# A change to a kernel

A Trainium2 kernel in raw Bass. Each change is traced through the code before it is run; then its result is given, and at the end why.

## The inputs

From the reference program:

~~~python
kernel_name = 'mk_gnn_resnorm_d2_gnn_r16_66db2a'
~~~

The reference program's inputs, by name, type and shape:

~~~text
x: float32 [3125, 256]
src: int32 [100000]
dst: int32 [100000]
edge_type_4: int32 [100000]
L0_gnn_W: float32 [256, 256]
L1_gnn_weights: float32 [4, 4, 256, 256]
L1_gnn_roots: float32 [4, 256, 256]
L1_gnn_biases: float32 [4, 256]
L1_gnn_ln_gamma: float32 [4, 256]
L1_gnn_ln_beta: float32 [4, 256]
~~~

## The kernel

This version passes the check below. Parts that the changes do not touch are left out, as marked.

~~~python
import concourse.bass as bass
from concourse import mybir
from contextlib import ExitStack
def build_program(nc, x, src, dst, etype, w0, weights, roots, biases, gammas, betas, out,
                  h0_table, h_table, inv_dram):
    f32, f16, i32 = mybir.dt.float32, mybir.dt.float16, mybir.dt.int32
    ALU = mybir.AluOpType
    ACT = mybir.ActivationFunctionType
    AXX = mybir.AxisListType.X
    N, D = x.shape
    E = src.shape[0]
    L, R = weights.shape[0], weights.shape[1]
    P = 128
    NW = -(-N // P)
    TAIL = N - (NW - 1) * P
    NPAD = NW * P
    KT = D // P
    EP = 125
    EC = E // EP
    assert EP * EC == E
    NT = (E + NW * (P - 1)) // P
    HALF = 13
    BODY = 2 * HALF
    NG = NT // BODY
    assert NG * BODY == NT
    MT = NT + HALF
    RING = HALF
# ... lines 28 to 40 stand in the diff
    with ctx:
        def sb(name, shape, dt=f32):
            return ctx.enter_context(nc.sbuf_tensor(name, shape, dt))
        def sem(name):
            return ctx.enter_context(nc.semaphore(name))
        ident = sb("ident", [P, P])
        ones = sb("ones", [P, P])
        before = sb("before", [EP, EP])
        iota = sb("iota", [P, R * P])
        iota16 = sb("iota16", [P, NT], f16)
        zeros16 = sb("zeros16", [P, 512], f16)
        g_src = sb("g_src", [P, NT], i32)
        g_rel = sb("g_rel", [P, NT], i32)
# ... lines 54 to 60 stand in the diff
        arena = sb("arena", [P, 12800 + 6400])
        X1 = arena[:, 0:NW * D]
        expo = arena[:, 6400:6400 + CD]
        acc = arena[:, 12800:12800 + NW * D]
        inv_b = arena[:, 0:R * NPAD]
# ... lines 66 to 68 left out
        found = sb("found", [P, 2, R, P], f16)
        w0_sb = sb("w0_sb", [P, KT, D])
        w_sb = sb("w_sb", [P, KT, R, D])
        root_sb = sb("root_sb", [P, KT, D])
# ... lines 73 to 79 stand in the diff
        gap = sb("gap", [P, NW])
        sd = sb("sd", [P, NW])
        rstd = sb("rstd", [P, NW])
        nmr = sb("nmr", [P, NW])
        x_win = sb("x_win", [P, D])
        neg_node = sb("neg_node", [P, MT])
        square = hout[:, :, :].rearrange("p a b -> p (a b)")[:, 0:HALF * P]
        at = [0]
        def tmp(cols, dt=f32):
            a = arena[0:EP, at[0]:at[0] + cols]
# ... lines 90 to 103 stand in the diff
                              .rearrange("p (b s n) -> p b s n", b=2, s=SB) for k in range(2))
        slot_a, slot_b = (cells[:, (4 + k) * batch:(5 + k) * batch]
                          .rearrange("p (s n) -> p s n", s=SB) for k in range(2))
        a_i = msg[:, 0:4, :].rearrange("p a b -> p (a b)")[:, 0:NT].bitcast(i32)
        b_i = msg[:, 4:8, :].rearrange("p a b -> p (a b)")[:, 0:NT].bitcast(i32)
        c_i = msg[:, 8:12, :].rearrange("p a b -> p (a b)")[:, 0:NT].bitcast(i32)
        tot = sb("tot", [P, NW])
# ... lines 111 to 113 left out
        t_start = sb("t_start", [P, NW])
        run0 = sb("run0", [P, NW])
        cnt = sb("cnt", [P, R * NW])
        inv = sb("inv", [P, R * NW])
        inv_t = sb("inv_t", [R * NW, P])
        deg = sb("deg", [P, NW])
        deg1 = sb("deg1", [P, NW])
        deg_s = sb("deg_s", [P, NW])
        banks = [ctx.enter_context(nc.psum_tensor(f"bank{i}", [P, 512], f32)) for i in range(8)]
# ... lines 123 to 129 stand in the diff
        s_w0 = sem("s_w0")
        s_w = sem("s_w")
        s_root = sem("s_root")
        s_gb = sem("s_gb")
        s_const = sem("s_const")
        s_pool = sem("s_pool")
        s_dve = sem("s_dve")
# ... lines 137 to 139 left out
        s_sort_mm = sem("s_sort_mm")
        s_sorted = sem("s_sorted")
        s_inv = sem("s_inv")
        s_inv_t = sem("s_inv_t")
        s_inv_s = sem("s_inv_s")
        s_inv_w = sem("s_inv_w")
        s_inv_b = sem("s_inv_b")
        s_deg = sem("s_deg")
        s_degs = sem("s_degs")
        s_dis = sem("s_dis")
        s_xpad = sem("s_xpad")
        s_tp = sem("s_tp")
        s_xt = sem("s_xt")
        s_hmm = sem("s_hmm")
        s_hev = sem("s_hev")
        s_hw = [sem(f"s_hw{j}") for j in range(CW)]
# ... lines 156 to 162 left out
        s_rstd = sem("s_rstd")
        s_norm = sem("s_norm")
        s_min = sem("s_min")
        s_exp = sem("s_exp")
        s_xr = sem("s_xr")
        s_apart = sem("s_apart")
        s_h0 = sem("s_h0")
        s_lane = sem("s_lane")
        s_ab = sem("s_ab")
        s_sq = sem("s_sq")
        s_xw = sem("s_xw")
        s_rt = sem("s_rt")
        s_rx = sem("s_rx")
# ... lines 176 to 181 stand in the diff
        ACC0 = NPS
        BUF = 2
        SORT0 = SU
        block = ctx.enter_context(nc.Block())
        def cols(tensor, start, n):
            return tensor[:, bass.ds(start, n)]
        def apart(eng):
            eng.sem_inc(s_apart, 1)
        @block.sync
        def _(sp):
            for lst, at_ in ((src, src_i), (dst, dst_i), (etype, typ_i)):
                sp.dma_start(at_, lst.rearrange("(p t) -> p t", p=EP)).then_inc(s_edges, 16)
# ... lines 194 to 196 left out
            sp.wait_ge(s_xpad, 1)
            sp.dma_start(xv[0:TAIL, NW - 1, :], x[(NW - 1) * P:N, :]).then_inc(s_x, 16)
            sp.dma_start(w0_sb[:, :, :], w0.rearrange("(k p) o -> p k o", p=P)).then_inc(s_w0, 16)
# ... lines 200 to 204 left out
            def load_root(l):
# ... lines 206 to 208 left out
                sp.dma_start(bias_sb[:, :], biases[bass.ds(l, 1), :]).then_inc(s_root, 16)
            def load_affine(l):
                for v, to in ((gammas, gamma_sb), (betas, beta_sb)):
                    sp.dma_start(to[:, :], v[bass.ds(l, 1), :].to_broadcast([P, D])
                                 ).then_inc(s_gb, 16)
# ... lines 214 to 224 stand in the diff
                with sp.Fori(0, NC) as c:
                    for j in range(CW):
                        if first:
                            sp.wait_ge(s_h0, c * CW + (j + 1))
                        else:
                            sp.wait_ge(s_hev, hq * NW + c * CW + (BUF + j + 1))
                        if first:
                            sp.dma_start(h0_view[bass.ds(c * CW + j, 1), :, :]
                                         .rearrange("w p o -> (w p) o"),
                                         hout[:, j, 0:D]).then_inc(s_hw[j], 16)
                        else:
                            sp.dma_start(h_view[bass.ds(c * CW + j, 1), :, :, :]
                                         .rearrange("w p r o -> (w p) r o"),
# ... lines 238 to 243 stand in the diff
                load_weights(q)
                sp.wait_ge(s_rm, q * NW)
                load_root(q)
                store_products(q + 1, False)
                sp.wait_ge(s_xr, (q + 1) * NC)
# ... lines 249 to 255 stand in the diff
            sp.dma_start(out[(NW - 1) * P:N, :], ov[0:TAIL, NW - 1, :]).then_inc(s_out, 16)
            sp.wait_ge(s_out, (NC + 1) * 16)
        @block.gpsimd
        def _(pool):
            pool.memset(X[:, (NW - 1) * D:NW * D], 0.0).then_inc(s_xpad, 1)
# ... lines 261 to 266 left out
            pool.memset(before[:, :], 1.0).then_inc(s_pool, 1)
            pool.memset(ident[:, :], 0.0).then_inc(s_pool, 1)
            pool.wait_ge(s_pool, 1)
            pool.affine_select(out=before[:, :], in_=before[:, :], compare_op=ALU.is_gt, fill=0.0,
                               base=0, pattern=[[1, EP]], channel_multiplier=-1)
            pool.wait_ge(s_pool, 2)
# ... lines 273 to 278 stand in the diff
                    apart(pool)
                    pool.memset(acc[:, c * CD:(c + 1) * CD], 0.0).then_inc(s_zero, 1)
            def gather(q, table):
                for j in range(CW):
                    pool.wait_ge(s_hw[j], (q + 1) * (16 * NC))
                apart(pool)
                with pool.Fori(0, NG) as g:
                    for k in range(BODY):
                        if k % HALF == 0:
                            pool.wait_ge(s_idx, q * (2 * NG) + g * 2 + (k // HALF + 1))
                        pool.wait_ge(s_mm, q * NT + g * BODY + (MM0 + k + 1 - RING))
# ... lines 290 to 298 left out
            zero_sums(L)
            gather(L, h_table)
        @block.tensor
# ... lines 302 to 330 stand in the diff
                    pe.wait_ge(s_x, 32)
# ... lines 332 to 345 stand in the diff
                        pe.wait_ge(s_xw, (q - 1) * NW + g + 1)
                        for h in range(KT):
                            tp = pe.transpose(root_t_ps[:, h * P:(h + 1) * P],
                                              x_win[:, h * P:(h + 1) * P], ident[:, :])
# ... lines 350 to 362 left out
                    pe.wait_ge(s_acc, q * NT + g * BODY + (ACC0 + k + 1 - lag))
                    pe.matmul(agg_ps[k % NPS][:, 0:D], emat[:, k, :], msg[:, k % RING, :],
                              start=True, stop=True).then_inc(s_mm, 1)
            def aggregate(q, root=True):
                pe.wait_ge(s_hev, q * NW + (BUF + NW))
# ... lines 368 to 381 left out
            pe.wait_ge(s_hev, BUF + NW)
            sums = [(sa_ps[0], HB), (sa_ps[1], HB), (sb_ps[0], HB), (sb_ps[1], HB),
                    (cnt_ps, R * NW)]
            for ps, n in sums:
                mm = pe.matmul(ps[:, 0:n], zeros16[0:EP, 0:P], zeros16[0:EP, 0:n],
                               start=True, stop=False)
            mm.then_inc(s_sort_mm, SORT0)
            with pe.Fori(0, EC // SU) as i:
                for k in range(SU):
                    b, m = divmod(k, SB)
                    pe.wait_ge(s_hot, i * SU + (k + 1))
                    pe.wait_ge(s_ab, i * SU + (k + 1))
# ... lines 394 to 398 left out
                    pe.matmul(cnt_ps[:, 0:R * NW], node_hot[:, b, m, :], rw_hot[:, b, m, :],
                              start=False, stop=False).then_inc(s_sort_mm, 1)
            for ps, n in sums:
                mm = pe.matmul(ps[:, 0:n], zeros16[0:EP, 0:P], zeros16[0:EP, 0:n],
                               start=False, stop=True)
# ... lines 404 to 410 stand in the diff
                aggregate(q)
                products(q + 1, False)
            aggregate(L)
        @block.scalar
        def _(act):
# ... lines 416 to 439 stand in the diff
                act.wait_ge(s_mm, q * NT + g * BODY + (MM0 - HALF + h * HALF))
                act.copy(idx[:, h * HALF:(h + 1) * HALF],
                         cols(table, g * BODY + h * HALF, HALF)).then_inc(s_idx, 1)
            def serve_messages(q):
                with act.Fori(0, NW) as g:
                    for h in range(2):
                        copy_row_numbers(q, g, h, g_rel)
                    act.copy(x_win[:, :], cols(X, g * D, D)).then_inc(s_xw, 1)
                    act.wait_ge(s_rt, (q - 1) * NW + g + 1)
                    act.copy(xt[:, 0, :], root_t_ps[:, 0:D]).then_inc(s_rx, 1)
# ... lines 450 to 465 left out
            def root_of_variance(q):
                act.wait_ge(s_stat, q + 1)
                act.activation(sd[:, :], sd[:, :], ACT.Sqrt).then_inc(s_sd, 1)
                act.wait_ge(s_rstd, q + 1)
            def normalise(c, to):
                for j in range(CW):
                    a = act.activation(cols(to, c * CD + j * D, D), cols(acc, c * CD + j * D, D),
                                       ACT.Identity, bias=cols(nmr, c * CW + j, 1),
                                       scale=cols(rstd, c * CW + j, 1))
                a.then_inc(s_norm, 1)
# ... lines 476 to 483 stand in the diff
                    if m == 0:
                        act.wait_ge(s_lane, i * 2 + (b + 1))
                    act.wait_ge(s_sort_mm, i * SU + (SORT0 + k + 1 - SB))
                    for slot, val in ((slot_a, val_a), (slot_b, val_b)):
                        a = act.activation(slot[:, m, :], lane_hot[:, b, m, :], ACT.Copy,
# ... lines 489 to 491 left out
            act.activation(deg_s[:, :], deg1[:, :], ACT.Sqrt).then_inc(s_degs, 1)
            act.wait_ge(s_dis, 1)
            def scale_rows(c, reused):
                for j in range(CW):
                    if reused:
                        act.wait_ge(s_hw[j], c * 16)
                    act.activation(hout[:, j, 0:D], cols(acc, c * CD + j * D, D), ACT.Copy,
                                   scale=cols(dis, c * CW + j, 1)).then_inc(s_h0, 1)
            scale_rows(0, False)
            with act.Fori(1, NC) as c:
# ... lines 502 to 507 stand in the diff
                    copy_row_numbers(0, g, h, g_src)
                    edge_matrices(g * BODY + (h + 1) * HALF, (1 - h) * HALF,
# ... lines 510 to 532 stand in the diff
            with act.Fori(1, NC) as c:
                normalise(c, acc)
# ... lines 535 to 541 stand in the diff
            steps = [0]
            def done(ins, more=0):
                steps[0] += 1
                ins.then_inc(s_dve, 1)
                dve.wait_ge(s_dve, more + steps[0])
            dve.sem_inc(s_ra, 1)
            dve.wait_ge(s_edges, 48)
# ... lines 549 to 557 stand in the diff
            done(dve.tensor_scalar(val_b, t1_i, 1.0, None, ALU.add))
# ... lines 559 to 572 stand in the diff
            done(dve.tensor_scalar(n_tiles_i[:, :], misc_ps[:, 64:64 + NW], float(P - 1), None,
                                   ALU.add))
            done(dve.tensor_scalar(n_tiles_i[:, :], n_tiles_i[:, :], 7, None,
                                   ALU.arith_shift_right))
            done(dve.tensor_copy(n_tiles[:, :], n_tiles_i[:, :]))
            done(dve.tensor_tensor_scan(t_end[:, :], ones[:, 0:NW], n_tiles[:, :], 0.0,
                                        ALU.mult, ALU.add))
            done(dve.tensor_tensor(t_start[:, :], t_end[:, :], n_tiles[:, :], ALU.subtract))
# ... lines 581 to 624 stand in the diff
            dve.reciprocal(inv[:, :], inv[:, :]).then_inc(s_inv, 1)
# ... lines 626 to 631 stand in the diff
                dve.tensor_scalar(b_i[:, half], sb_ps[b][:, 0:HB], -1.0, None, ALU.add)
                done(dve.tensor_scalar(c_i[:, half], sb_ps[b][:, 0:HB], -1.0, 0.0, ALU.add,
                                       ALU.max))
            done(dve.tensor_scalar(b_i, b_i, 3, None, ALU.arith_shift_right))
            done(dve.memset(node[:, NT:MT], -1.0))
            done(dve.memset(weight[:, NT:MT], 0.0))
            done(dve.tensor_copy(node[:, 0:NT], b_i))
            done(dve.tensor_scalar(neg_node[:, :], node[:, :], -1.0, None, ALU.mult))
            done(dve.tensor_scalar(c_i, c_i, 7, LOWBITS, ALU.bitwise_and,
                                   ALU.logical_shift_left))
            done(dve.tensor_scalar(b_i, a_i, 2, None, ALU.arith_shift_right))
            done(dve.tensor_tensor(g_src[:, :], b_i, c_i, ALU.bitwise_or))
# ... lines 644 to 664 stand in the diff
                if free is not None:
                    dve.wait_ge(s_mm, free)
                dve.tensor_scalar(emat[:, k % BODY, :], iota[:, 0:P], cols(node, t, 1),
                                  cols(weight, t, 1), ALU.is_equal, ALU.mult
# ... lines 669 to 671 left out
            def add_tiles(q, g, first, root):
                for h in range(2):
                    _, wins = nc.values_load_multi_w_load_instructions(
                        win_i[0:1, bass.ds(g * BODY + h * HALF, HALF)],
                        engines=[mybir.EngineType.DVE], min_val=0, max_val=NW - 1,
                        skip_runtime_bounds_check_because="a tile's window is below NW")
                    for i in range(HALF):
                        k = h * HALF + i
                        t = g * BODY + k
                        if first:
                            dve.scalar_tensor_tensor(
                                found[:, k % 2, :, :], key_v, cols(key, t, 1),
                                inv_v[:, :, bass.ds(wins[i], 1), :]
                                .rearrange("p r w d -> p r (w d)"),
                                ALU.is_equal, ALU.mult, accum_out=cols(weight, t, 1))
                        else:
                            edge_matrix(t + HALF, k + HALF,
                                        q * NT + g * BODY + (MM0 + k + HALF + 1 - BODY))
                        dve.wait_ge(s_mm, q * NT + g * BODY + (MM0 + k + 1))
                        dve.wait_ge(s_acc, q * NT + g * BODY + (ACC0 + k))
                        a = cols(acc, wins[i] * D, D)
                        dve.tensor_tensor(a, a, agg_ps[k % NPS][:, 0:D], ALU.add
                                          ).then_inc(s_acc, 1)
                        if root and k == 16:
                            dve.wait_ge(s_rm, (q - 1) * NW + g + 1)
                            dve.wait_ge(s_acc, q * NT + g * BODY + (ACC0 + k + 1))
                            a = cols(acc, g * D, D)
# ... lines 699 to 705 stand in the diff
                        add_tiles(q, g, True, False)
                else:
                    for k in range(HALF):
                        edge_matrix(k, k, None)
                    dve.wait_ge(s_zero, q * NC)
# ... lines 711 to 721 stand in the diff
                done(dve.tensor_scalar(mean[:, :], mean[:, :], 0.5, None, ALU.mult), more)
                done(dve.tensor_tensor(gap[:, :], mean_e, mean_o, ALU.subtract), more)
                done(dve.scalar_tensor_tensor(gap[:, :], gap[:, :], 0.25, gap[:, :],
                                              ALU.mult, ALU.mult), more)
                done(dve.tensor_tensor(sd[:, :], dev_e, dev_o, ALU.add), more)
                done(dve.scalar_tensor_tensor(sd[:, :], sd[:, :], 1.0 / D, gap[:, :],
                                              ALU.mult, ALU.add), more)
                dve.tensor_scalar(sd[:, :], sd[:, :], EPS, None, ALU.add).then_inc(s_stat, 1)
                dve.wait_ge(s_sd, q + 1)
                done(dve.reciprocal(rstd[:, :], sd[:, :]), more)
                dve.scalar_tensor_tensor(nmr[:, :], mean[:, :], -1.0, rstd[:, :],
# ... lines 733 to 759 stand in the diff
                n = steps[0]
                with dve.Fori(0, NC) as c:
                    steps[0] = n
                    m = c * 3 + more
                    y = cols(acc, c * CD, CD)
                    y3 = y.rearrange("p (w d) -> p w d", w=CW)
                    xc = cols(X, c * CD, CD)
                    dve.wait_ge(s_norm, q * NC + c + 1)
                    for v, op in ((gamma_sb, ALU.mult), (beta_sb, ALU.add)):
                        done(dve.tensor_tensor(y3, y3, v[:, :].rearrange("p (w d) -> p w d", w=1)
                                               .to_broadcast([P, CW, D]), op), m)
# ... lines 771 to 798 stand in the diff
    import numpy as _np
    import concourse.bacc as _bacc
# ... lines 801 to 815 left out
    inv_dram = nc.dram_tensor("inv_dram", (r * rows // 128, 128), f32, kind="Internal").ap()
# ... lines 817 to 819 left out
~~~

## The check

Each version is built for the chip and then run in the instruction-level simulator with its race detector on. The run must end, and the outputs must be finite and agree with the reference within bounds. A version can fail by a data race, a semaphore race, a deadlock, NaN or inf, wrong values, a read of memory that it has not written, or a refusal by the build. The simulator fills memory that was never written with NaN and refuses most reads of bytes that still belong to an earlier tile.

## Change 1, to the kernel above

~~~diff
--- before.py
+++ after.py
@@ -28,13 +28,15 @@
     NPS = 4
     SB = 8
     SU = 2 * SB
-    SR = 4
+    SR = 8
     HB = NT // 2
     assert HB * 2 == NT and HB <= 512 and EC % SU == 0
     CW = 5
     NC = NW // CW
+    SLOT = (0, 1, 0, 1, 2)
     CD = CW * D
     EPS = 1e-5
+    ACT_CHUNKS = 2
     LOWBITS = 9
     LOW = 1 << LOWBITS
     ctx = ExitStack()
@@ -54,7 +56,8 @@
         node = sb("node", [P, MT])
         key = sb("key", [P, NT])
         weight = sb("weight", [P, MT])
-        win_f = sb("win_f", [P, NT])
+        win_f = sb("win_f", [1, NT])
+        win_ge = sb("win_ge", [1, NT])
         win_i = sb("win_i", [1, NT], i32)
         dis = sb("dis", [P, NW])
         X = sb("X", [P, NW * D])
@@ -73,7 +76,7 @@
         bias_sb = sb("bias_sb", [1, D])
         gamma_sb = sb("gamma_sb", [P, D])
         beta_sb = sb("beta_sb", [P, D])
-        xt = sb("xt", [P, 2, D])
+        xt = sb("xt", [P, 3, D])
         hout = sb("hout", [P, CW, R * D])
         stats = sb("stats", [P, NW, 6])
         mean = sb("mean", [P, NW])
@@ -90,14 +93,19 @@
             at[0] += cols
             return a if dt is f32 else a.bitcast(dt)
         src_i, dst_i, typ_i = tmp(EC, i32), tmp(EC, i32), tmp(EC, i32)
-        hit = src_i.bitcast(f16)[:, 0:EC]
-        run, one_row = (v.bitcast(f32) for v in (dst_i, typ_i))
         t1_i, t2_i = tmp(EC, i32), tmp(EC, i32)
-        d_hi, d_lo, val_a, val_b, rel_win = tmp(EC // 2, f16), tmp(EC), tmp(EC), tmp(EC), tmp(EC)
-        pos, pos_hi, pos_lo = tmp(EC), tmp(EC), tmp(EC)
-        tile_hot = tmp(SR * NT // 2, f16).rearrange("p (s n) -> p s n", s=SR)
+        hits = (src_i.bitcast(f16)[:, 0:EC], src_i.bitcast(f16)[:, EC:2 * EC],
+                tmp(EC // 2, f16))
+        runs = (dst_i.bitcast(f32), t2_i.bitcast(f32), tmp(EC))
+        one_row = typ_i.bitcast(f32)
+        EX = EC + SB
+        d_hi, val_a, val_b, pos = tmp(EC // 2, f16), tmp(EC), tmp(EC), tmp(EC)
+        d_lo, rel_win, pos_hi, pos_lo = tmp(EX), tmp(EX), tmp(EC), tmp(EX)
         rw_hot = tmp(SU * R * NW // 2, f16).rearrange("p (b s n) -> p b s n", b=2, s=SB)
         assert at[0] <= 12800
+        tile_hot = (arena[0:EP, 0:SR * NT // 2].bitcast(f16)
+                    .rearrange("p (s n) -> p s n", s=SR))
+        assert SR * NT // 2 <= 5 * EC
         cells = emat[0:EP, :, :].rearrange("p a b -> p (a b)").bitcast(f16)
         batch = SB * P
         lane_hot, node_hot = (cells[:, k * 2 * batch:(k + 1) * 2 * batch]
@@ -123,7 +131,7 @@
         agg_ps = banks[0:NPS]
         xt_ps = banks[0:2]
         root_t_ps, root_ps = banks[6], banks[7]
-        rel_ps = [banks[4:6], banks[6:8]]
+        rel_ps = [banks[2:4], banks[4:6], banks[6:8]]
         sa_ps, sb_ps, cnt_ps, misc_ps, inv_ps = banks[0:2], banks[2:4], banks[4], banks[5], banks[6]
         s_edges = sem("s_edges")
         s_x = sem("s_x")
@@ -176,6 +184,14 @@
         s_rm = sem("s_rm")
         s_ra = sem("s_ra")
         s_zero = sem("s_zero")
+        s_pos0 = sem("s_pos0")
+        s_rank = sem("s_rank")
+        s_ranked = sem("s_ranked")
+        s_win = sem("s_win")
+        s_decoded = sem("s_decoded")
+        s_outn = sem("s_outn")
+        s_stats = sem("s_stats")
+        s_x1 = sem("s_x1")
         s_final = sem("s_final")
         s_out = sem("s_out")
         MM0 = BODY
@@ -214,11 +230,6 @@
             load_weights(0)
             load_root(0)
             load_affine(0)
-            sp.wait_ge(s_inv_s, 1)
-            sp.dma_start(inv_dram[:, :], inv_t[:, :]).then_inc(s_inv_w, 16)
-            sp.wait_ge(s_inv_w, 16)
-            sp.dma_start(inv_b, inv_dram.rearrange("(a r) d -> a (r d)", a=1)
-                         .to_broadcast([P, R * NPAD])).then_inc(s_inv_b, 16)
             h0_view = h0_table.rearrange("(w p) o -> w p o", p=P)
             h_view = h_table.rearrange("(r w p) o -> w p r o", r=R, p=P)
             def store_products(hq, first):
@@ -238,6 +249,11 @@
                                          hout[:, j, :].rearrange("p (r o) -> p r o", r=R)
                                          ).then_inc(s_hw[j], 16)
             store_products(0, True)
+            sp.wait_ge(s_inv_s, 1)
+            sp.dma_start(inv_dram[:, :], inv_t[:, :]).then_inc(s_inv_w, 16)
+            sp.wait_ge(s_inv_w, 16)
+            sp.dma_start(inv_b, inv_dram.rearrange("(a r) d -> a (r d)", a=1)
+                         .to_broadcast([P, R * NPAD])).then_inc(s_inv_b, 16)
             store_products(1, False)
             with sp.Fori(1, L) as q:
                 sp.wait_ge(s_hmm, q * NW + (BUF + NW))
@@ -249,7 +265,10 @@
                 load_affine(q)
             ov = acc.rearrange("p (w d) -> p w d", w=NW)
             for c in range(NC):
-                sp.wait_ge(s_norm, (L + 1) * NC + c + 1)
+                if c < ACT_CHUNKS:
+                    sp.wait_ge(s_norm, (L + 1) * NC + c + 1)
+                else:
+                    sp.wait_ge(s_outn, c - ACT_CHUNKS + 1)
                 w0_, w1 = c * CW, min((c + 1) * CW, NW - 1)
                 sp.dma_start(out[w0_ * P:w1 * P, :].rearrange("(w p) d -> p w d", p=P),
                              ov[:, w0_:w1, :]).then_inc(s_out, 16)
@@ -273,6 +292,24 @@
             pool.affine_select(out=ident[:, :], in_=ident[:, :], compare_op=ALU.not_equal,
                                fill=1.0, base=0, pattern=[[-1, P]], channel_multiplier=1
                                ).then_inc(s_const, 1)
+            pool.wait_ge(s_pos0, 1)
+            pool.sem_inc(s_ranked, BUF)
+            with pool.Fori(0, NW // CW) as i:
+                for j in range(CW):
+                    pool.wait_ge(s_rank, i * CW + (j + 2))
+                    pool.wait_ge(s_ranked, i * CW + (BUF + j))
+                    pool.tensor_tensor(pos, pos, runs[SLOT[j]], ALU.add).then_inc(s_ranked, 1)
+            steps = 2
+            pool.memset(win_f[:, :], -1.0).then_inc(s_pool, 1)
+            for w in range(NW):
+                pool.wait_ge(s_pool, w * 2 + (steps + 1))
+                pool.tensor_scalar(win_ge[:, :], iota16[0:1, :], t_start[0:1, w:w + 1],
+                                   None, ALU.is_ge).then_inc(s_pool, 1)
+                pool.wait_ge(s_pool, w * 2 + (steps + 2))
+                pool.tensor_tensor(win_f[:, :], win_f[:, :], win_ge[:, :], ALU.add
+                                   ).then_inc(s_pool, 1)
+            pool.wait_ge(s_pool, steps + 1 + 2 * NW)
+            pool.tensor_copy(win_i[:, :], win_f[:, :]).then_inc(s_win, 1)
             def zero_sums(q):
                 for c in range(NC):
                     pool.wait_ge(s_xr, (q - 1) * NC + (c + 1))
@@ -302,29 +339,31 @@
         def _(pe):
             pe.wait_ge(s_const, 1)
             pe.sem_inc(s_hmm, BUF)
-            def transpose_window(hq, c, j):
-                n = hq * NW + c * CW + j
-                pe.wait_ge(s_xt, n + (BUF if j == 0 else BUF - 1))
+            def transpose_window(hq, w, first):
+                c, j = divmod(w, CW)
+                if j == 0 and not first:
+                    pe.wait_ge(s_xr, (hq - 1) * NC + (c + 1))
+                pe.wait_ge(s_xt, hq * NW + (w + (BUF if j == 0 else BUF - 1)))
                 for k in range(KT):
                     tp = pe.transpose(xt_ps[j % 2][:, k * P:(k + 1) * P],
-                                      X[:, c * CD + j * D + k * P:c * CD + j * D + (k + 1) * P],
-                                      ident[:, :])
+                                      X[:, w * D + k * P:w * D + (k + 1) * P], ident[:, :])
                 tp.then_inc(s_tp, 1)
-            def multiply_window(hq, c, j, first):
-                n = hq * NW + c * CW + j
-                pe.wait_ge(s_xt, n + (BUF + 1))
-                pe.wait_ge(s_hev, n + (BUF if j == 0 else BUF - 1))
-                xk = [xt[:, j % 2, k * P:(k + 1) * P] for k in range(KT)]
+            def multiply_window(hq, w, first):
+                s = SLOT[w % CW]
+                pe.wait_ge(s_xt, hq * NW + (w + BUF + 1))
+                pe.wait_ge(s_hev, hq * NW + (w + BUF - 1))
+                xk = [xt[:, s, k * P:(k + 1) * P] for k in range(KT)]
                 if first:
                     for k in range(KT):
-                        mm = pe.matmul(rel_ps[j % 2][0][:, 0:D], xk[k], w0_sb[:, k, :],
+                        mm = pe.matmul(rel_ps[s][0][:, 0:D], xk[k], w0_sb[:, k, :],
                                        start=(k == 0), stop=(k == KT - 1))
                 else:
                     for h in range(2):
                         for k in range(KT):
-                            mm = pe.matmul(rel_ps[j % 2][h][:, :], xk[k],
-                                      w_sb[:, k, 2 * h:2 * h + 2, :].rearrange("p r o -> p (r o)"),
-                                      start=(k == 0), stop=(k == KT - 1))
+                            mm = pe.matmul(rel_ps[s][h][:, :], xk[k],
+                                           w_sb[:, k, 2 * h:2 * h + 2, :]
+                                           .rearrange("p r o -> p (r o)"),
+                                           start=(k == 0), stop=(k == KT - 1))
                 mm.then_inc(s_hmm, 1)
             def products(hq, first):
                 if first:
@@ -332,14 +371,11 @@
                     pe.wait_ge(s_w0, 16)
                 else:
                     pe.wait_ge(s_w, hq * (16 * KT))
-                for c in range(NC):
-                    if not first:
-                        pe.wait_ge(s_xr, (hq - 1) * NC + c + 1)
-                    transpose_window(hq, c, 0)
-                    for j in range(CW):
-                        if j + 1 < CW:
-                            transpose_window(hq, c, j + 1)
-                        multiply_window(hq, c, j, first)
+                transpose_window(hq, 0, first)
+                for w in range(NW):
+                    if w + 1 < NW:
+                        transpose_window(hq, w + 1, first)
+                    multiply_window(hq, w, first)
             def tile_products(q, g, root):
                 for k in range(BODY):
                     if root and k == 3:
@@ -404,7 +440,7 @@
             mm.then_inc(s_sorted, 1)
             pe.wait_ge(s_inv, 1)
             pe.transpose(inv_ps[0:R * NW, 0:P], inv[:, :], ident[:, :]).then_inc(s_inv_t, 1)
-            pe.wait_ge(s_dis, 1)
+            pe.wait_ge(s_decoded, 1)
             aggregate(0, False)
             products(1, False)
             with pe.Fori(1, L) as q:
@@ -416,24 +452,21 @@
             act.sem_inc(s_xt, BUF)
             act.sem_inc(s_hev, BUF)
             def copy_transpose(hq, c, j):
-                n = hq * NW + c * CW + j
-                act.wait_ge(s_tp, n + 1)
-                act.wait_ge(s_hmm, n + (BUF if j == 0 else BUF - 1))
-                act.copy(xt[:, j % 2, :], xt_ps[j % 2][:, 0:D]).then_inc(s_xt, 1)
+                act.wait_ge(s_tp, hq * NW + c * CW + (j + 1))
+                act.wait_ge(s_hmm, hq * NW + c * CW + (BUF + j - 1))
+                act.copy(xt[:, SLOT[j % CW], :], xt_ps[j % CW % 2][:, 0:D]).then_inc(s_xt, 1)
             def copy_products(hq, c, j, first):
-                n = hq * NW + c * CW + j
-                act.wait_ge(s_hmm, n + (BUF + 1))
+                ps = rel_ps[SLOT[j]]
+                act.wait_ge(s_hmm, hq * NW + c * CW + (BUF + j + 1))
                 if first:
-                    act.copy(cols(acc, c * CD + j * D, D), rel_ps[j % 2][0][:, 0:D]
-                             ).then_inc(s_hev, 1)
+                    act.copy(cols(acc, c * CD + j * D, D), ps[0][:, 0:D]).then_inc(s_hev, 1)
                 else:
                     act.wait_ge(s_hw[j], (hq * NC + c) * 16)
-                    act.copy(hout[:, j, 0:2 * D], rel_ps[j % 2][0][:, :])
-                    act.copy(hout[:, j, 2 * D:4 * D], rel_ps[j % 2][1][:, :]).then_inc(s_hev, 1)
-            def copy_chunk(hq, c, first=False):
-                copy_transpose(hq, c, 0)
+                    act.copy(hout[:, j, 0:2 * D], ps[0][:, :])
+                    act.copy(hout[:, j, 2 * D:4 * D], ps[1][:, :]).then_inc(s_hev, 1)
+            def copy_chunk(hq, c, first=False, last=False):
                 for j in range(CW):
-                    if j + 1 < CW:
+                    if not (last and j == CW - 1):
                         copy_transpose(hq, c, j + 1)
                     copy_products(hq, c, j, first)
             def copy_row_numbers(q, g, h, table):
@@ -476,8 +509,10 @@
             def exponentials(q, c):
                 act.wait_ge(s_min, (q - 1) * NC + c + 1)
                 act.activation(expo, expo, ACT.Exp).then_inc(s_exp, 1)
-            with act.Fori(0, NC) as c:
+            copy_transpose(0, 0, 0)
+            with act.Fori(0, NC - 1) as c:
                 copy_chunk(0, c, True)
+            copy_chunk(0, NC - 1, True, last=True)
             with act.Fori(0, EC // SU) as i:
                 for k in range(SU):
                     b, m = divmod(k, SB)
@@ -502,6 +537,7 @@
                 scale_rows(c, True)
             for j in range(CW):
                 act.wait_ge(s_hw[j], 16 * NC)
+            act.wait_ge(s_decoded, 1)
             edge_matrices(0, 0, 0, False)
             with act.Fori(0, NG) as g:
                 for h in range(2):
@@ -510,23 +546,27 @@
                                   g * 2 + (h + 1), True)
             root_of_variance(0)
             normalise(0, X)
-            with act.Fori(1, NC) as c:
+            normalise(1, X)
+            copy_transpose(1, 0, 0)
+            with act.Fori(2, NC) as c:
                 normalise(c, X)
-                copy_chunk(1, c - 1)
-            copy_chunk(1, NC - 1)
+                copy_chunk(1, c - 2)
+            copy_chunk(1, NC - 2)
+            copy_chunk(1, NC - 1, last=True)
             with act.Fori(1, L) as q:
                 serve_messages(q)
                 root_of_variance(q)
                 normalise(0, acc)
                 normalise(1, acc)
                 exponentials(q, 0)
+                copy_transpose(q + 1, 0, 0)
                 with act.Fori(2, NC) as c:
                     normalise(c, acc)
                     exponentials(q, c - 1)
                     copy_chunk(q + 1, c - 2)
                 exponentials(q, NC - 1)
                 copy_chunk(q + 1, NC - 2)
-                copy_chunk(q + 1, NC - 1)
+                copy_chunk(q + 1, NC - 1, last=True)
             serve_messages(L)
             root_of_variance(L)
             normalise(0, acc)
@@ -535,7 +575,7 @@
                 exponentials(L, c - 1)
             exponentials(L, NC - 1)
             root_of_variance(L + 1)
-            with act.Fori(0, NC) as c:
+            with act.Fori(0, ACT_CHUNKS) as c:
                 normalise(c, acc)
         @block.vector
         def _(dve):
@@ -549,9 +589,9 @@
             dve.wait_ge(s_const, 1)
             done(dve.tensor_scalar(t1_i, dst_i, 7, None, ALU.arith_shift_right))
             dve.tensor_copy(d_hi, t1_i)
-            done(dve.scalar_tensor_tensor(rel_win, typ_i, float(NW), t1_i, ALU.mult, ALU.add))
+            done(dve.scalar_tensor_tensor(rel_win[:, 0:EC], typ_i, float(NW), t1_i, ALU.mult, ALU.add))
             done(dve.tensor_scalar(t1_i, dst_i, P - 1, None, ALU.bitwise_and))
-            dve.tensor_copy(d_lo, t1_i)
+            dve.tensor_copy(d_lo[:, 0:EC], t1_i)
             done(dve.tensor_scalar(t1_i, t1_i, 3, None, ALU.logical_shift_left))
             done(dve.tensor_scalar(t2_i, src_i, LOWBITS, None, ALU.arith_shift_right))
             done(dve.tensor_tensor(t1_i, t1_i, t2_i, ALU.bitwise_or))
@@ -559,14 +599,20 @@
             done(dve.tensor_scalar(t2_i, src_i, LOW - 1, 2, ALU.bitwise_and,
                                    ALU.logical_shift_left))
             done(dve.tensor_tensor(t2_i, t2_i, typ_i, ALU.bitwise_or))
+            dve.memset(d_lo[:, EC:EX], 0.0)
+            dve.memset(rel_win[:, EC:EX], 0.0)
+            dve.memset(pos_lo[:, EC:EX], 0.0)
             done(dve.tensor_copy(val_a, t2_i))
             done(dve.memset(one_row, 1.0))
-            with dve.Fori(0, NW) as w:
-                c = dve.tensor_scalar(hit, d_hi, iota[0:EP, bass.ds(w, 1)], None,
-                                      ALU.is_equal, ALU.add, accum_out=tot[0:EP, bass.ds(w, 1)])
-                c.then_inc(s_dve, 1)
-                dve.wait_ge(s_dve, w + (steps[0] + 1))
+            with dve.Fori(0, NW // CW) as i:
+                for j in range(CW):
+                    w = i * CW + j
+                    dve.tensor_scalar(hits[j % 2], d_hi, iota[0:EP, bass.ds(w, 1)], None,
+                                      ALU.is_equal, ALU.add, accum_out=tot[0:EP, bass.ds(w, 1)]
+                                      ).then_inc(s_dve, 1)
+                    dve.wait_ge(s_dve, w + (steps[0]))
             steps[0] += NW
+            dve.wait_ge(s_dve, steps[0])
             done(dve.memset(pos, 0.0))
             dve.sem_inc(s_tot, 1)
             dve.wait_ge(s_base, 1)
@@ -581,44 +627,63 @@
             done(dve.scalar_tensor_tensor(run0[0:EP, :], t_start[0:EP, :], float(P),
                                           misc_ps[0:EP, 0:NW], ALU.mult, ALU.add))
             done(dve.tensor_scalar(run0[0:EP, :], run0[0:EP, :], -1.0, None, ALU.add))
-            n0 = steps[0]
-            with dve.Fori(0, NW) as w:
-                steps[0] = n0
-                m = w * 4
-                done(dve.tensor_scalar(hit, d_hi, iota[0:EP, bass.ds(w, 1)], None,
-                                       ALU.is_equal), m)
-                done(dve.tensor_tensor_scan(run, one_row, hit, run0[0:EP, bass.ds(w, 1)],
-                                            ALU.mult, ALU.add), m)
-                done(dve.tensor_tensor(run, run, hit, ALU.mult), m)
-                done(dve.tensor_tensor(pos, pos, run, ALU.add), m)
-            steps[0] = n0 + 4 * NW
+            dve.sem_inc(s_pos0, 1)
+            def hit_row(w, slot):
+                return dve.tensor_scalar(hits[slot], d_hi, iota[0:EP, bass.ds(w, 1)], None,
+                                         ALU.is_equal)
+            dve.sem_inc(s_rank, 1)
+            done(hit_row(0, 0))
+            with dve.Fori(0, NW // CW) as i:
+                before_body = i * (2 * CW) + steps[0]
+                for j in range(CW):
+                    w = i * CW + j
+                    run, hit = runs[SLOT[j]], hits[SLOT[j]]
+                    dve.wait_ge(s_ranked, w + (BUF - 1))
+                    dve.wait_ge(s_dve, before_body + 2 * j)
+                    dve.tensor_tensor_scan(run, one_row, hit, run0[0:EP, bass.ds(w, 1)],
+                                           ALU.mult, ALU.add).then_inc(s_dve, 1)
+                    dve.wait_ge(s_rank, w + 1)
+                    hit_row(w + 1, SLOT[(j + 1) % CW]).then_inc(s_dve, 1)
+                    dve.wait_ge(s_dve, before_body + (2 * j + 1))
+                    dve.tensor_tensor(run, run, hit, ALU.mult).then_inc(s_rank, 1)
+            steps[0] += 2 * NW
+            dve.wait_ge(s_ranked, BUF + NW)
             done(dve.tensor_copy(t1_i, pos))
             done(dve.tensor_scalar(t2_i, t1_i, 7, None, ALU.arith_shift_right))
             done(dve.tensor_copy(pos_hi, t2_i))
             done(dve.tensor_scalar(t2_i, t1_i, P - 1, None, ALU.bitwise_and))
-            done(dve.tensor_copy(pos_lo, t2_i))
+            done(dve.tensor_copy(pos_lo[:, 0:EC], t2_i))
             def spread(v, t, n):
                 return (v[:, bass.ds(t, SB)].rearrange("p (s n) -> p s n", n=1)
                         .to_broadcast([EP, SB, n]))
             def lanes(n):
                 return (iota16[0:EP, 0:n].rearrange("p (s n) -> p s n", s=1)
                         .to_broadcast([EP, SB, n]))
+            def lane_part(b, t):
+                dve.tensor_tensor(lane_hot[:, b, :, :], lanes(P), spread(pos_lo, t, P),
+                                  ALU.is_equal).then_inc(s_lane, 1)
+            def node_part(b, t):
+                dve.tensor_tensor(node_hot[:, b, :, :], lanes(P), spread(d_lo, t, P),
+                                  ALU.is_equal)
+            def window_part(b, t):
+                dve.tensor_tensor(rw_hot[:, b, :, :], lanes(R * NW),
+                                  spread(rel_win, t, R * NW), ALU.is_equal)
+            parts = {3: lane_part, 5: node_part, 6: window_part}
+            for part in parts.values():
+                part(0, 0)
             with dve.Fori(0, EC // SU) as i:
                 for b in range(2):
                     t = i * SU + b * SB
-                    dve.wait_ge(s_sort_mm, i * SU + (SORT0 + b * SB - SB))
-                    dve.tensor_tensor(lane_hot[:, b, :, :], lanes(P), spread(pos_lo, t, P),
-                                      ALU.is_equal).then_inc(s_lane, 1)
-                    dve.tensor_tensor(node_hot[:, b, :, :], lanes(P), spread(d_lo, t, P),
-                                      ALU.is_equal)
-                    dve.tensor_tensor(rw_hot[:, b, :, :], lanes(R * NW),
-                                      spread(rel_win, t, R * NW), ALU.is_equal)
                     for m in range(SB):
                         k = b * SB + m
                         dve.wait_ge(s_sort_mm, i * SU + (SORT0 + k + 1 - SR))
                         dve.tensor_scalar(tile_hot[:, k % SR, :], iota16[0:EP, :],
                                           pos_hi[:, bass.ds(t + m, 1)], None,
                                           ALU.is_equal).then_inc(s_hot, 1)
+                        if m == 3:
+                            dve.wait_ge(s_sort_mm, i * SU + (SORT0 + b * SB))
+                        if m in parts:
+                            parts[m](1 - b, t + SB)
             dve.wait_ge(s_sorted, 1)
             done(dve.tensor_copy(cnt[:, :], cnt_ps[:, 0:R * NW]))
             done(dve.tensor_scalar(inv[:, :], cnt[:, :], 1.0, None, ALU.max))
@@ -626,6 +691,12 @@
             done(dve.tensor_reduce(deg[:, :], cnt[:, :].rearrange("p (r w) -> p w r", r=R),
                                    AXX, ALU.add))
             dve.tensor_scalar(deg1[:, :], deg[:, :], 1.0, None, ALU.max).then_inc(s_deg, 1)
+            dve.wait_ge(s_degs, 1)
+            done(dve.reciprocal(deg_s[:, :], deg_s[:, :]))
+            dve.scalar_tensor_tensor(dis[:, :], deg[:, :], 0.0, deg_s[:, :],
+                                     ALU.is_gt, ALU.mult).then_inc(s_dis, 1)
+            dve.wait_ge(s_inv_t, 1)
+            dve.tensor_copy(inv_t[:, :], inv_ps[0:R * NW, 0:P]).then_inc(s_inv_s, 1)
             for b in range(2):
                 half = slice(b * HB, (b + 1) * HB)
                 dve.tensor_copy(a_i[:, half], sa_ps[b][:, 0:HB])
@@ -644,21 +715,10 @@
             done(dve.tensor_scalar(a_i, a_i, 3, None, ALU.bitwise_and))
             dve.scalar_tensor_tensor(g_rel[:, :], a_i, float(NPAD), g_src[:, :],
                                      ALU.mult, ALU.add)
-            done(dve.scalar_tensor_tensor(key[:, :], a_i, float(P), node[:, 0:NT],
-                                          ALU.mult, ALU.add))
-            dve.wait_ge(s_inv_t, 1)
-            dve.tensor_copy(inv_t[:, :], inv_ps[0:R * NW, 0:P]).then_inc(s_inv_s, 1)
-            dve.wait_ge(s_degs, 1)
-            done(dve.reciprocal(deg_s[:, :], deg_s[:, :]))
-            dve.scalar_tensor_tensor(dis[:, :], deg[:, :], 0.0, deg_s[:, :],
-                                     ALU.is_gt, ALU.mult).then_inc(s_dis, 1)
-            done(dve.memset(win_f[:, :], -1.0))
-            with dve.Fori(0, NW) as w:
-                dve.scalar_tensor_tensor(win_f[:, :], iota16[:, :], t_start[:, bass.ds(w, 1)],
-                                         win_f[:, :], ALU.is_ge, ALU.add).then_inc(s_dve, 1)
-                dve.wait_ge(s_dve, w + (steps[0] + 1))
-            steps[0] += NW
-            done(dve.tensor_copy(win_i[:, :], win_f[0:1, :]))
+            dve.scalar_tensor_tensor(key[:, :], a_i, float(P), node[:, 0:NT],
+                                     ALU.mult, ALU.add).then_inc(s_decoded, 1)
+            dve.wait_ge(s_decoded, 1)
+            dve.wait_ge(s_win, 1)
             dve.wait_ge(s_h0, NW)
             dve.memset(acc, 0.0).then_inc(s_acc, ACC0)
             def edge_matrix(t, k, free):
@@ -699,7 +759,7 @@
                             dve.tensor_tensor(a, a, root_ps[:, 0:D], ALU.add
                                               ).then_inc(s_ra, 1)
                             dve.wait_ge(s_ra, (q - 1) * NW + g + 2)
-            def messages(q, first):
+            def messages(q, first, last=False):
                 if first:
                     dve.wait_ge(s_inv_b, 16)
                     with dve.Fori(0, NG) as g:
@@ -711,11 +771,19 @@
                     apart(dve)
                     with dve.Fori(0, NW) as g:
                         add_tiles(q, g, False, True)
-                    with dve.Fori(NW, NG) as g:
+                    if last:
+                        with dve.Fori(NW, NW + NC) as g:
+                            add_tiles(q, g, False, False)
+                            xc = cols(X, (g - NW) * CD, CD)
+                            dve.tensor_tensor(xc, xc, cols(X1, (g - NW) * CD, CD), ALU.add
+                                              ).then_inc(s_x1, 1)
+                    with dve.Fori(NW + NC if last else NW, NG) as g:
                         add_tiles(q, g, False, False)
-            def statistics(w, more):
-                done(dve.bn_stats(stats[:, bass.ds(w, 1), :].rearrange("p w s -> p (w s)"),
-                                  cols(acc, w * D, D)), more)
+                    if last:
+                        dve.wait_ge(s_x1, NC)
+            def statistics(w):
+                return dve.bn_stats(stats[:, bass.ds(w, 1), :].rearrange("p w s -> p (w s)"),
+                                    cols(acc, w * D, D))
             def scales(q, more):
                 mean_e, dev_e, mean_o, dev_o = (stats[:, :, k] for k in (1, 2, 4, 5))
                 done(dve.tensor_tensor(mean[:, :], mean_e, mean_o, ALU.add), more)
@@ -733,27 +801,31 @@
                                          ALU.mult, ALU.mult).then_inc(s_rstd, 1)
             messages(0, True)
             dve.wait_ge(s_acc, ACC0 + NT)
-            n0 = steps[0]
-            with dve.Fori(0, NW) as w:
-                steps[0] = n0
-                done(dve.scalar_tensor_tensor(cols(acc, w * D, D), cols(acc, w * D, D),
-                                              cols(dis, w, 1), cols(X, w * D, D),
-                                              ALU.mult, ALU.add), w * 2)
-                statistics(w, w * 2)
-            steps[0] = n0 + 2 * NW
+            with dve.Fori(0, NC) as c:
+                for j in range(CW):
+                    w = c * CW + j
+                    dve.scalar_tensor_tensor(cols(acc, w * D, D), cols(acc, w * D, D),
+                                             cols(dis, w, 1), cols(X, w * D, D),
+                                             ALU.mult, ALU.add).then_inc(s_dve, 1)
+                dve.wait_ge(s_dve, c * CW + (steps[0] + CW))
+                for j in range(CW):
+                    st = statistics(c * CW + j)
+                st.then_inc(s_stats, 1)
+            steps[0] += NW
+            dve.wait_ge(s_stats, NC)
             scales(0, 0)
             with dve.Fori(0, NC) as c:
                 dve.wait_ge(s_norm, c + 1)
                 dve.tensor_copy(cols(X1, c * CD, CD), cols(X, c * CD, CD)).then_inc(s_xr, 1)
             def relational(q, more, last=False):
-                messages(q, False)
+                messages(q, False, last)
                 dve.wait_ge(s_acc, q * NT + (ACC0 + NT))
                 apart(dve)
-                n = steps[0]
-                with dve.Fori(0, NW) as w:
-                    steps[0] = n
-                    statistics(w, w + more)
-                steps[0] = n + NW
+                with dve.Fori(0, NC) as c:
+                    for j in range(CW):
+                        st = statistics(c * CW + j)
+                    st.then_inc(s_stats, 1)
+                dve.wait_ge(s_stats, q * NC + NC)
                 scales(q, more)
                 dve.wait_ge(s_gb, q * 32)
                 apart(dve)
@@ -771,28 +843,34 @@
                     dve.tensor_scalar(expo, y, 0.0, None, ALU.min).then_inc(s_min, 1)
                     dve.wait_ge(s_exp, (q - 1) * NC + c + 1)
                     done(dve.scalar_tensor_tensor(y, y, 0.0, expo, ALU.max, ALU.add), m)
-                    dve.scalar_tensor_tensor(xc, y, -1.0, xc, ALU.add, ALU.add
-                                             ).then_inc(s_xr, 1)
-                    if last:
-                        dve.wait_ge(s_xr, q * NC + c + 1)
-                        dve.tensor_tensor(y, xc, cols(X1, c * CD, CD), ALU.add
-                                          ).then_inc(s_final, 1)
-                        dve.wait_ge(s_final, c * (CW + 1) + 1)
+                    if not last:
+                        dve.scalar_tensor_tensor(xc, y, -1.0, xc, ALU.add, ALU.add
+                                                 ).then_inc(s_xr, 1)
+                    else:
+                        dve.scalar_tensor_tensor(y, y, -1.0, xc, ALU.add, ALU.add
+                                                 ).then_inc(s_final, 1)
+                        dve.wait_ge(s_final, c + 1)
                         for j in range(CW):
-                            dve.bn_stats(stats[:, bass.ds(c * CW + j, 1), :]
-                                         .rearrange("p w s -> p (w s)"),
-                                         cols(acc, c * CD + j * D, D)).then_inc(s_final, 1)
-                        dve.wait_ge(s_final, c * (CW + 1) + (CW + 1))
+                            st = statistics(c * CW + j)
+                        st.then_inc(s_stats, 1)
                 steps[0] = n + 3 * NC
             n0 = steps[0]
-            per_layer = NW + 7 + 3 * NC
+            per_layer = 7 + 3 * NC
             with dve.Fori(1, L) as q:
                 steps[0] = n0
                 relational(q, (q - 1) * per_layer)
                 assert steps[0] == n0 + per_layer
             steps[0] = n0 + (L - 1) * per_layer
             relational(L, 0, last=True)
+            dve.wait_ge(s_stats, (L + 2) * NC)
             scales(L + 1, 0)
+            dve.wait_ge(s_rstd, L + 2)
+            for c in range(ACT_CHUNKS, NC):
+                for w in range(c * CW, (c + 1) * CW):
+                    a = dve.tensor_scalar(acc[:, w * D:(w + 1) * D], acc[:, w * D:(w + 1) * D],
+                                          rstd[:, w:w + 1], nmr[:, w:w + 1],
+                                          ALU.mult, ALU.add)
+                a.then_inc(s_outn, 1)
 _INS = ['x', 'src', 'dst', 'edge_type_4', 'L0_gnn_W', 'L1_gnn_weights', 'L1_gnn_roots',
         'L1_gnn_biases', 'L1_gnn_ln_gamma', 'L1_gnn_ln_beta']
 def kernel(**inputs):
~~~

### Trace

1. Hunks in order.
   - Constants: SR 4→8, `SLOT=(0,1,0,1,2)`, `ACT_CHUNKS=2`.
   - Buffers: `win_f` shrinks to one row, `win_ge` is new, `xt` gets 3 slots.
   - Arena: `hits` (3), `runs` (3), padded `d_lo/rel_win/pos_lo`; `tile_hot` overlays the arena start.
   - `rel_ps` gets three pairs, banks 2–7. Eight semaphores are added.
   - SP: the `inv_dram` DMAs move after `store_products(0, True)`; output waits are split between `s_norm` and `s_outn`.
   - Pool: accumulates `pos`, builds `win_f`/`win_i`.
   - PE: a flat window pipeline; waits `s_decoded` instead of `s_dis`.
   - ACT: copies run one window ahead across chunks; the last normalisation covers 2 chunks.
   - DVE: totals loop with lagging wait, pipelined rank loop, prefetched one-hots, earlier `dis`/`inv_t`, `s_stats`, X1 folded into the last messages, last chunks normalised on DVE.

2. Sizes. 6400 = NW·D and two relations fill 512 columns, so D=256, NW=25, NC=5, CD=1280. The NT and EC asserts fit E=100000, EC=800, NT=806, NG=31. Arena tmp: 4000+400+800+400+2400+808+808+800+808+800 = 12024, within 12800. `tile_hot` needs 8·403=3224, within 4000.

3. SBUF total. Through `X`: 57804 B. Arena 76800 gives 134604. `emat`, `msg`, `idx` (declarations left out, sizes taken from use) about 26728, giving 161332. `found` to `root_sb` 14336, bias/gamma/beta 3072, `xt` 3072, `hout` 20480 give 202292. The small ones add about 7700, near 210000 against about 212800 usable. It fits on this estimate.

4. Arena aliases. `tile_hot` covers src, dst, typ, t1 and 24 columns of t2. The last t2 read is `done(dve.tensor_copy(pos_lo[:, 0:EC], t2_i))`, and Pool's reads of `runs` end by `dve.wait_ge(s_ranked, BUF + NW)`. Both precede the first `tile_hot` write.

5. Totals loop. `dve.tensor_scalar(hits[j % 2], ...)` followed by `dve.wait_ge(s_dve, w + (steps[0]))`. With S = steps: after op w is issued, the wait asks for S+w, so ops 0..w−1 have finished and op w may be in flight. Trip i=0: j=0→slot 0, 1→slot 1, 2→slot 0, 3→slot 1, 4→slot 0. Before op 2 (slot 0), the wait after op 1 confirmed op 0: closed. Before op 5 (i=1, j=0, slot 0), the wait after op 4 asks S+4, which confirms ops 0..3. Op 4 also writes slot 0. Is anything else between them? Only the loop branch. So op 5 writes `hits[0]` with op 4's write of the same bytes not awaited. It recurs at 9→10, 14→15 and 19→20; CW is odd, so parity breaks at every back edge.

6. Does that count when both are DVE? The removed loop waited `w + (steps[0] + 1)`, which covered the previous op itself. The untouched `found[:, k % 2, :, :]` pairs two slots with a wait confirming the preceding tile, and BODY=26 is even, so it never repeats a slot. The Trainium skill says the start-to-start DRAIN gap is no data-visibility fence and that an op can overlap its predecessor's last writes. It does not state a rule for two writes. The contents of `hits` here are never read, so values would be unaffected; what remains is two unordered writes to the same memory.

7. Rank loop. `scan` w waits `s_ranked ≥ w+1`, so adds 0..w−2 are done; SLOT reuse distance is at least 2 (w=5 follows w=2). `hit_row(w+1)` waits `s_rank ≥ w+1`, so multiply w−1 is done. Counts: two `s_dve` incs per j, and `before_body + 2*j` includes hit_row(w). Last trip: hit_row(25) reads column 25 of `iota`, in range. Here SLOT keeps the 4→0 boundary apart, unlike step 5.

8. Pool. `s_pool` is 2 on the printed lines; the memset makes 3, w=0 waits 3 then 4, w=24 ends at 53, and the last wait is 3+50=53. `t_start` was written before `s_pos0`. `pos` adds wait `s_rank ≥ w+2`, met by multiply w. `win_i` is awaited by `dve.wait_ge(s_win, 1)`. Operands are all SBUF.

9. Prefetched one-hots. At b=1, m=3 the wait is i·16+16+8, so batch 0's eight matmuls are done before buffer 0 is rewritten. The last prefetch reads 800..807, zeroed by the three memsets. `s_hot` of k=8 follows `window_part` at m=6, so PE sees a complete batch. `s_lane` reaches i·2+b+1 in step.

10. Banks. `rel_ps[0]` shares banks 2,3 with `agg_ps`; `transpose_window` for w=0 waits `s_xr`, which follows all DVE sums. `aggregate` waits `s_hev` for all windows. Decode reads of banks 0–3 and the `inv_ps` read precede `s_decoded`, which PE awaits.

11. Window pipeline. tr5 reuses bank 0 after tr4 and waits `s_xt ≥ 7`, meaning copies 0..4. ct4 needs mul2, which PE issues earlier: no cycle. tr5 also needs `s_xr` of chunk 1; ACT has run `exponentials(q, 1)` before `copy_chunk(q+1, 0)`. `xt` and `rel_ps` slots recur at distance 2 or more, with waits confirming w−2.

12. Moved `inv_b` DMA: it follows `s_inv_s`, after `s_sorted`, when arena temporaries are dead. SP's `s_h0` needs `s_dis`, now earlier on DVE, so no cycle.

13. Last layer. X is changed only from group 25 on, after `s_rm` for g=0..24 proved every `x_win` copy done. Groups 25..29 and 30 fit NG=31. `s_stats` totals (L+2)·5; `s_rstd` reaches L+2; `s_outn` reaches 3 for c=4. All counts meet.

14. Weighing. Deadlock, counts, banks and space close. The one open place is step 5: `hits[j % 2]` at the boundary w=4→5, whose wait falls one increment short of the earlier write. It comes early in the run and on every schedule. A data race reported there is the forecast; the doubt is whether two in-order DVE writes are counted as unordered.

Verdict before the run: it fails with a data race (chance of passing: 27 in 100).

### Result

The version failed with a data race.

~~~text
RaceCondition: Single-core race (core 0)
WRITE(arena) without proper synchronization with prior op WRITE(arena) which is DVE instruction #21, but this WRITE is only synchronized with DVE instructions through #20.
Prior Instruction I-4895 : DVE TensorScalarPtr out=[dt.float16@arena_set:[[38400, 125], [1, 800]], dt.float32@tot_set:R[DVE_tmp_4893][[25, 125], [1, 1]]] in=[dt.float16@arena_set+10400:[[38400, 125], [1, 800]], dt.float32@iota_set:R[DVE_tmp_4896][[512, 125], [1, 1]]] op0=AluOpType.is_equal reverse0=False op1=AluOpType.add reverse1=False apply_transpose=False is_tensor_scalar_addr=False is_scalar_tensor_tensor=False is_tensor_tensor_scan=False negate_second_output=False  update:S[s_dve]++1
Current Instruction I-4847 : DVE TensorScalarPtr out=[dt.float16@arena_set:[[38400, 125], [1, 800]], dt.float32@tot_set:R[DVE_tmp_4845][[25, 125], [1, 1]]] in=[dt.float16@arena_set+10400:[[38400, 125], [1, 800]], dt.float32@iota_set:R[DVE_tmp_4848][[512, 125], [1, 1]]] op0=AluOpType.is_equal reverse0=False op1=AluOpType.add reverse1=False apply_transpose=False is_tensor_scalar_addr=False is_scalar_tensor_tensor=False is_tensor_tensor_scan=False negate_second_output=False  update:S[s_dve]++1
~~~

## Trying a fix

Step 5 found this fault. Instruction #21, on which the current write is not synchronized, and that write both put `dt.float16@arena_set` at offset 0, which is `hits[0]`: the j=4 write and the next trip's j=0 write. The lagging wait needs slots that stay two apart across the back edge, as `SLOT` gives.

~~~diff
--- before.py
+++ after.py
@@ -608,5 +608,5 @@
                 for j in range(CW):
                     w = i * CW + j
-                    dve.tensor_scalar(hits[j % 2], d_hi, iota[0:EP, bass.ds(w, 1)], None,
+                    dve.tensor_scalar(hits[SLOT[j]], d_hi, iota[0:EP, bass.ds(w, 1)], None,
                                       ALU.is_equal, ALU.add, accum_out=tot[0:EP, bass.ds(w, 1)]
                                       ).then_inc(s_dve, 1)
~~~

The slots now run 0, 1, 0, 1, 2 and then 0 again, so a slot recurs no sooner than two windows later, and the lagging wait has confirmed that earlier write. `hits[2]` is a separate 400-column piece already counted in the arena, and no semaphore count moves. The rank loop starts after all totals are awaited. The risk left is a second fault in the rank, sorting or window pipelines, which the early stop hid; their printed counts close. Chance of passing: 82 in 100.

The patched version passed the check.

The run confirms that the totals loop and the rest of the change pass together; the patched version was not run on a chip. The patch cures the fault: each slot's earlier write is now confirmed before the slot is rewritten. The lagging wait stays, and so do all the counts; the loop merely uses a third slot. The wait could be mended instead, back to `w + (steps[0] + 1)`, at the cost of the lag.

## Why change 1 failed

The rule comes from the race message: a DVE write to bytes that an earlier DVE write touched needs a wait or an explicit drain that covers that write, although both run on one engine. Before the change one `hit` was enough, because each op was followed by a wait for itself.

The code settles that a chip's results would not change: the values these ops leave in `hits` are never read, the `tot` columns differ, and a full wait ends the loop.

The trace in hindsight. The forecast was right, and step 5 decided it by running the slots across the back edge. The message agrees with steps 2 and 3 where it prints shapes: 800 columns, 25 windows, an arena row of 38400 fp16, and `d_hi` at 10400 fp16, which is 5200 words.

Step 6 left open whether two in-order DVE writes count as unordered; the first run settles that for this checker. Step 3 rested on declarations left out, and the build's acceptance settles that the space suffices. The patched version passes with the rest of the change, so the deadlock and wait checks of steps 7 to 13 hold in the simulator.

To carry over. When a per-op wait is relaxed to lag by one and the output is double-buffered by `j % 2` in a loop body of odd length, check the slot pair across the back edge, even for scratch that nothing reads.
